# A change to a kernel

A Trainium2 kernel in raw Bass. Each change is traced through the code before it is run; then its result is given, and at the end why.

## The kernel

This version passes the check below. Parts that the changes do not touch are left out, as marked.

~~~python
import concourse.bass as bass
from concourse import mybir
from contextlib import ExitStack
def bass_gnn_then_top1_ffn(
    nc: bass.Bass,
    x: bass.AP,
    src: bass.AP,
    dst: bass.AP,
    edge_weight: bass.AP,
    gnn_w: bass.AP,
    gate_w: bass.AP,
    gate_b: bass.AP,
    w1: bass.AP,
    b1: bass.AP,
    w2: bass.AP,
    b2: bass.AP,
    out: bass.AP,
):
    f32 = mybir.dt.float32
    i32 = mybir.dt.int32
    u32 = mybir.dt.uint32
    ALU = mybir.AluOpType
    ACT = mybir.ActivationFunctionType
    AX = mybir.AxisListType
    P = 128
    N, D = x.shape
    E = src.shape[0]
    NE = gate_w.shape[1]
    F = w1.shape[2]
    KD = D // P
    KF = F // P
    EPS = 1e-5
    FLT_MAX = 3.4028234663852886e38
    BLOCKS = -(-N // P)
    LASTROWS = N - (BLOCKS - 1) * P
    GB = 7
    GROUPS = BLOCKS // GB
    assert GROUPS * GB == BLOCKS and GROUPS % 2 == 0 and GROUPS >= 6
    TILES = -(-E // P)
    TC = -(-(TILES + BLOCKS - 1) // P)
    STEPS = TC * P
    FULLT = E // P
    TAILE = E - FULLT * P
    U = 16
    ITER = STEPS // U
    CHAINS = 4
    assert STEPS % U == 0 and (TC - 1) * P <= FULLT and BLOCKS <= P and TAILE > 0
    SPLIT = 4
    PIECES = 11
    PACE = 4
    DUMP = N
    ACCR = 99
    ACCROWS = P * ACCR
    assert ACCROWS >= max(N + P, BLOCKS * P) and ACCR % PIECES == 0 and N * D % (P * (PIECES - 1)) == 0
    CAP = max(1, -(-5 * N // (4 * NE)))
    SLOTS = -(-CAP // 512) * 512
    QT = 4
    QUADS = SLOTS // (QT * P)
    XW = D + 4
    RSTD, NMR, PRB, TOK = D, D + 1, D + 2, D + 3
    TRASH = NE * SLOTS
    assert QUADS % 2 == 0 and NE % 2 == 0
    acc = [nc.dram_tensor(f"acc{c}", (ACCROWS, D), f32).ap() for c in range(CHAINS)]
    support_dram = nc.dram_tensor("support_dram", (BLOCKS * P, D), f32).ap()
    buf = nc.dram_tensor("buf", (TRASH, XW), f32).ap()
    ctx = ExitStack()
    with ctx:
        def sb(name, shape, dt=f32):
            return ctx.enter_context(nc.sbuf_tensor(name, shape, dt))
        def sem(name):
            return ctx.enter_context(nc.semaphore(name))
        big = sb("big", [P, BLOCKS * XW])
        work = sb("work", [P, 12288])
        cols = sb("cols", [P, STEPS, 3])
        pre = sb("pre", [P, 5120])
        def view(region, at, *shape):
            size = 1
            for n in shape:
                size *= n
            v = region[:, at:at + size]
            if len(shape) == 2:
                v = v.rearrange("p (a b) -> p a b", a=shape[0])
            if len(shape) == 3:
                v = v.rearrange("p (a b c) -> p a b c", a=shape[0], b=shape[1])
            return v, at + size
        S, _ = view(big, 0, BLOCKS, D)
        xr, _ = view(big, 0, BLOCKS, XW)
        hT, at = view(big, 0, 2 * KF, QT * P)
        fin_rows, at = view(big, at, 2 * QT, XW)
        fxn, at = view(big, at, QT, D)
        fxT, at = view(big, at, 2 * KD, QT * P)
        res, at = view(big, at, 2 * QT, D)
        guard, at = view(big, at, 6, D)
        masks, at = view(big, at, 2, D)
        masks = masks.bitcast(i32)
        assert at <= BLOCKS * XW
        srcR, at = view(work, 0, TC, P)
        dstR, at = view(work, at, TC, P)
        dstS, at = view(work, at, TC, P)
        wR, at = view(work, at, TC, P)
        OH, at = view(work, at, TC, 2 * P)
        btab = work[0:1, at:at + STEPS].bitcast(i32)
        bpack = work[0:1, at + STEPS:at + STEPS + STEPS // 4].bitcast(i32)
        bpart = work[0:1, 0:STEPS // 2].bitcast(i32).rearrange("a (n k) -> a n k", n=2)
        assert at + STEPS + STEPS // 4 <= 12288
        msg, at = view(work, 0, 8, D)
        gsb, at = view(work, at, 4, P)
        ohw, at = view(work, at, 4, P)
        eqs, at = view(work, at, 4, P)
        junk, at = view(work, at, 2, P)
        w1s, at = view(work, 0, 2 * KD, F)
        w2s, at = view(work, at, 2 * KF, D)
        b2s, at = view(work, at, 2, D)
        assert at <= 12288
        xin, at = view(pre, 0, 2 * GB, D)
        xTs, at = view(pre, at, 2 * KD, P)
        rxn, at = view(pre, 0, 2, D)
        rxT, at = view(pre, at, 2 * KD, P)
        assert at <= 5120
        iota_i = sb("iota_i", [P, STEPS])
        ident = sb("ident", [P, P])
        ones = sb("ones", [P, P])
        before = sb("before", [P, P])
        dump_before = sb("dump_before", [P, P])
        dump_col = sb("dump_col", [P, 1])
        trash_col = sb("trash_col", [P, 1])
        tvals = sb("tvals", [P, TC])
        tokp1 = sb("tokp1", [P, BLOCKS])
        valid = sb("valid", [P, BLOCKS])
        zero = sb("zero", [P, 3 * D])
        Ws = sb("Ws", [P, KD, D])
        gws = sb("gws", [P, KD, NE])
        gbs = sb("gbs", [P, NE])
        b1s = sb("b1s", [P, NE, KF])
        scan_keep = sb("scan_keep", [P, NE, GB + 1])
        hi_i = sb("hi_i", [P, 2, TC], i32)
        keys = sb("keys", [P, 3, TC])
        late = sb("late", [P, 2])
        flag_f = sb("flag_f", [P, 1])
        flag_i = sb("flag_i", [P, 1], i32)
        brow = sb("brow", [P, 2, P])
        colring = sb("colring", [P, 2, 8, 3])
        dups = sb("dups", [P, 8])
        idxr = sb("idxr", [P, 8], u32)
        idxd = sb("idxd", [P, 1], u32)
        stats = sb("stats", [P, 2, GB, 6])
        mv = sb("mv", [P, 2, GB, 2])
        ve = sb("ve", [P, 2, GB])
        sd = sb("sd", [P, 2, GB])
        rs = sb("rs", [P, 2, GB])
        lg = sb("lg", [P, 2, GB, NE])
        pr = sb("pr", [P, 2, GB, NE])
        cand = sb("cand", [P, GB, NE])
        small = sb("small", [P, 8, GB])
        ohx = sb("ohx", [P, NE, GB + 1])
        cum = sb("cum", [P, NE, GB + 1])
        pos = sb("pos", [P, GB, NE])
# ... lines 158 to 164 left out
        ps = ctx.enter_context(nc.psum_tensor("ps", [P, 8, 512], f32))
        HB = (0, 1, 2, 7)
# ... lines 167 to 169 left out
        s_w = sem("s_w")
        s_gate = sem("s_gate")
        s_xin = [sem(f"s_xin{i}") for i in range(2)]
        s_xtail = sem("s_xtail")
        s_chain = [sem(f"s_chain{c}") for c in range(CHAINS)]
        s_bufz = sem("s_bufz")
        v_step = sem("v_step")
        s_late = sem("s_late")
# ... lines 178 to 180 left out
        s_selread = sem("s_selread")
        s_tables = sem("s_tables")
        s_var = sem("s_var")
        s_sd = sem("s_sd")
# ... lines 185 to 188 left out
        s_S = sem("s_S")
        s_col = sem("s_col")
        s_srow = sem("s_srow")
        s_eq = sem("s_eq")
# ... lines 193 to 211 left out
        s_graph = sem("s_graph")
        s_ld = [sem(f"s_ld{i}") for i in range(4)]
        s_sum = [sem(f"s_sum{i}") for i in range(4)]
        s_xr = sem("s_xr")
        r_var = sem("r_var")
        r_sd = sem("r_sd")
        r_rs = sem("r_rs")
        r_xn = sem("r_xn")
        r_xt = sem("r_xt")
        r_xts = sem("r_xts")
        r_lg = sem("r_lg")
        r_l = sem("r_l")
        r_ex = sem("r_ex")
        r_cum = sem("r_cum")
        r_pos = sem("r_pos")
        r_slot = sem("r_slot")
        s_disp = sem("s_disp")
        s_base = sem("s_base")
        s_routed = sem("s_routed")
        s_total = sem("s_total")
        s_live = sem("s_live")
        s_ew = [sem(f"s_ew{i}") for i in range(2)]
        s_rows = [sem(f"s_rows{i}") for i in range(2)]
        f_xn = sem("f_xn")
        f_xt = sem("f_xt")
        f_xts = sem("f_xts")
        f_h = sem("f_h")
        f_hs = sem("f_hs")
        f_y = sem("f_y")
        f_yread = sem("f_yread")
        f_res = sem("f_res")
        f_idx = sem("f_idx")
        f_v = sem("f_v")
        s_out = [sem(f"s_out{i}") for i in range(2)]
        block = ctx.enter_context(nc.Block())
        def since(eng, semaphore, count):
            if isinstance(count, int) and count <= 0:
                return
            eng.wait_ge(semaphore, count)
        def turns(eng, n, body):
            body(0)
            with eng.Fori(1, n - 1) as it:
                body(it)
            body(n - 1)
        def edge_rows(a, shift=0):
            n = (TC - 1) * P * P
            return a[0:n].rearrange("(c p e) -> p c e", p=P, e=P)
        x_groups = x[0:(GROUPS - 1) * GB * P, :].rearrange("(g j p) d -> g p j d", j=GB, p=P)
        LASTG = GROUPS - 1
        @block.sync
        def _(sp):
            sp.dma_start(Ws[:, :, :], gnn_w.rearrange("(k p) n -> p k n", p=P)).then_inc(s_w, 16)
            def load_edges():
                tabs = [(src, srcR.bitcast(i32)), (dst, dstR.bitcast(i32)), (edge_weight, wR)]
                sp.wait_ge(s_pad, 4)
                tail0 = (TC - 1) * P
                rows = FULLT - tail0
                for i, (a, r) in enumerate(tabs):
                    sp.dma_start(r[:, 0:TC - 1, :], edge_rows(a)).then_inc(s_edge[i], 16)
                    sp.dma_start(r[0:rows, TC - 1, :],
                                 a[tail0 * P:FULLT * P].rearrange("(p e) -> p e", e=P)).then_inc(s_edge[i], 16)
                    sp.dma_start(r[rows:rows + 1, TC - 1, 0:TAILE],
                                 a[FULLT * P:E].rearrange("(p e) -> p e", p=1)).then_inc(s_edge[i], 16)
                sh = dstS.bitcast(i32)
                sp.dma_start(sh[0:1, 0, 1:P], dst[0:P - 1].rearrange("(p e) -> p e", p=1)).then_inc(s_edge[3], 16)
                sp.dma_start(sh[1:P, 0, :], dst[P - 1:P * P - 1].rearrange("(p e) -> p e", e=P)).then_inc(s_edge[3], 16)
                sp.dma_start(sh[:, 1:TC - 1, :],
                             dst[P * P - 1:(TC - 1) * P * P - 1].rearrange("(c p e) -> p c e", p=P, e=P))\
                  .then_inc(s_edge[3], 16)
                sp.dma_start(sh[0:rows, TC - 1, :],
                             dst[tail0 * P - 1:FULLT * P - 1].rearrange("(p e) -> p e", e=P)).then_inc(s_edge[3], 16)
                sp.dma_start(sh[rows:rows + 1, TC - 1, 0:TAILE],
                             dst[FULLT * P - 1:E - 1].rearrange("(p e) -> p e", p=1)).then_inc(s_edge[3], 16)
            def load_x(it):
                for h in range(2):
                    last = isinstance(it, int) and 2 * it + h == LASTG
                    since(sp, s_xt, (it * 2 + h - 1) * GB)
                    if not last:
                        sp.dma_start(xin[:, h * GB:(h + 1) * GB, :],
                                     x_groups[bass.ds(it * 2 + h, 1), :, :, :].rearrange("a p j d -> p (a j) d"))\
                          .then_inc(s_xin[h], 16)
                        continue
                    at = LASTG * GB * P
                    sp.dma_start(xin[:, h * GB:(h + 1) * GB - 1, :],
                                 x[at:at + (GB - 1) * P, :].rearrange("(j p) d -> p j d", p=P)).then_inc(s_xin[h], 16)
                    sp.dma_start(xin[0:LASTROWS, (h + 1) * GB - 1, :], x[N - LASTROWS:N, :]).then_inc(s_xtail, 16)
                    sp.dma_start(xin[LASTROWS:P, (h + 1) * GB - 1, :], zero[0:P - LASTROWS, 0:D]).then_inc(s_xtail, 16)
            sp.wait_ge(s_const, 1)
            load_x(0)
            load_edges()
            with sp.Fori(1, GROUPS // 2 - 1) as it:
                load_x(it)
            load_x(GROUPS // 2 - 1)
            sp.dma_start(gws[:, :, :], gate_w.rearrange("(k p) n -> p k n", p=P)).then_inc(s_gate, 16)
            sp.dma_start(gbs[:, :], gate_b.rearrange("(a n) -> a n", a=1).to_broadcast([P, NE])).then_inc(s_gate, 16)
            flat = buf.rearrange("r w -> (r w)").rearrange("(p q f) -> p q f", p=P, f=TRASH * XW // P // 65)
            sp.dma_start(flat, zero[:, 0:flat.shape[2]].rearrange("p (a f) -> p a f", a=1)
                         .to_broadcast([P, 65, flat.shape[2]])).then_inc(s_bufz, 16)
            with nc.allow_non_contiguous_dma(reason="expert biases by column, once"):
                sp.dma_start(b1s[:, :, :], b1.rearrange("e (f p) -> p e f", p=P)).then_inc(s_gate, 16)
            sp.wait_ge(s_graph, 1)
            def load_expert(e, h):
                sp.dma_start(w1s[:, h * KD:(h + 1) * KD, :],
                             w1[bass.ds(e, 1), :, :].rearrange("a (k p) f -> p (a k) f", p=P)).then_inc(s_ew[h], 16)
                sp.dma_start(w2s[:, h * KF:(h + 1) * KF, :],
                             w2[bass.ds(e, 1), :, :].rearrange("a (k p) d -> p (a k) d", p=P)).then_inc(s_ew[h], 16)
                sp.dma_start(b2s[:, h, :], b2[bass.ds(e, 1), :].to_broadcast([P, D])).then_inc(s_ew[h], 16)
            load_expert(0, 0)
            for q in range(GROUPS + 4):
                if q >= 4:
                    g = q - 4
                    sp.wait_ge(s_xr, g + 1)
                    rows = GB if g < LASTG else GB - 1
                    sp.dma_start(out[g * GB * P:(g * GB + rows) * P, :].rearrange("(j p) d -> p j d", p=P),
                                 xr[:, g * GB:g * GB + rows, 0:D]).then_inc(s_base, 16)
                if q < GROUPS:
                    sp.dma_start(xr[:, q * GB:(q + 1) * GB, 0:D],
                                 acc[0][q * GB * P:(q + 1) * GB * P, :].rearrange("(j p) d -> p j d", p=P))\
                      .then_inc(s_ld[q % 4], 16)
            sp.dma_start(out[N - LASTROWS:N, :], xr[0:LASTROWS, BLOCKS - 1, 0:D]).then_inc(s_base, 16)
            sp.wait_ge(s_routed, 1)
            def ffn_loads(pair):
                for q in range(2 * QUADS):
                    n = pair * (2 * QUADS) + q
                    since(sp, f_res, (n - 1) * QT)
                    row = n * (QT * P)
                    sp.dma_start(fin_rows[:, (q % 2) * QT:(q % 2 + 1) * QT, :],
                                 buf[bass.ds(row, QT * P), :].rearrange("(i p) w -> p i w", p=P))\
                      .then_inc(s_rows[q % 2], 16)
                    if q == 0:
                        since(sp, f_res, pair * (2 * QUADS * QT))
                        load_expert(pair * 2 + 1, 1)
                    if q == QUADS and not (isinstance(pair, int) and pair == NE // 2 - 1):
                        sp.wait_ge(f_res, pair * (2 * QUADS * QT) + QUADS * QT)
                        load_expert(pair * 2 + 2, 0)
            turns(sp, NE // 2, ffn_loads)
        @block.gpsimd
        def _(pool):
            pool.memset(zero[:, :], 0.0).then_inc(s_const, 1)
            c = TC - 1
            pool.iota(srcR.bitcast(i32)[:, c, :], pattern=[[1, P]], base=DUMP, channel_multiplier=0).then_inc(s_pad, 1)
            pool.memset(dstR.bitcast(i32)[:, c, :], N - 1).then_inc(s_pad, 1)
            pool.memset(dstS.bitcast(i32)[:, c, :], N - 1).then_inc(s_pad, 1)
            pool.memset(wR[:, c, :], 0.0).then_inc(s_pad, 1)
            pool.memset(dstS.bitcast(i32)[0:1, 0, 0:1], 0).then_inc(s_const, 1)
            pool.memset(ones[:, :], 1.0).then_inc(s_const, 1)
            pool.memset(ident[:, :], 0.0).then_inc(s_const, 1)
            pool.memset(scan_keep[:, :, :], 1.0).then_inc(s_const, 1)
            pool.iota(iota_i[:, :], pattern=[[1, STEPS]], base=0, channel_multiplier=0,
                      allow_small_or_imprecise_dtypes=True).then_inc(s_const, 1)
            pool.iota(tvals[:, :], pattern=[[P, TC]], base=0, channel_multiplier=1,
                      allow_small_or_imprecise_dtypes=True).then_inc(s_const, 1)
            pool.iota(tokp1[:, :], pattern=[[P, BLOCKS]], base=1, channel_multiplier=1,
                      allow_small_or_imprecise_dtypes=True).then_inc(s_const, 1)
            pool.iota(dump_col[:, :], pattern=[[0, 1]], base=DUMP, channel_multiplier=1,
                      allow_small_or_imprecise_dtypes=True).then_inc(s_const, 1)
            pool.iota(trash_col[:, :], pattern=[[0, 1]], base=TRASH, channel_multiplier=1,
                      allow_small_or_imprecise_dtypes=True).then_inc(s_const, 1)
            pool.iota(dump_before[:, :], pattern=[[0, P]], base=DUMP, channel_multiplier=1,
                      allow_small_or_imprecise_dtypes=True).then_inc(s_const, 1)
            pool.wait_ge(s_const, 11)
            pool.affine_select(out=ident[:, :], in_=ident[:, :], compare_op=ALU.not_equal, fill=1.0, base=0,
                               pattern=[[-1, P]], channel_multiplier=1).then_inc(s_const, 1)
            pool.affine_select(out=before[:, :], in_=ones[:, :], compare_op=ALU.is_gt, fill=0.0, base=0,
                               pattern=[[1, P]], channel_multiplier=-1).then_inc(s_const, 1)
            pool.affine_select(out=dump_before[:, :], in_=dump_before[:, :], compare_op=ALU.is_gt, fill=0.0, base=0,
                               pattern=[[-1, P]], channel_multiplier=1).then_inc(s_const, 1)
            pool.memset(scan_keep[:, :, 0:1], 0.0).then_inc(s_const, 1)
            tail = (ACCROWS - N) * D // P
            flat_x = x.rearrange("r d -> (r d)").rearrange("(q p f) -> q p f", p=P, q=PIECES - 1)
            flat_0 = acc[0][0:N, :].rearrange("r d -> (r d)").rearrange("(q p f) -> q p f", p=P, q=PIECES - 1)
            for n in range(PIECES):
                for a in range(CHAINS):
                    count = n * CHAINS + a
                    if 0 < count * PACE <= BLOCKS:
                        pool.wait_ge(s_xt, count * PACE)
                    if a:
                        rows = acc[a][n * ACCROWS // PIECES:(n + 1) * ACCROWS // PIECES, :]
                        pool.dma_start(rows.rearrange("(p q r) d -> p q (r d)", p=P, r=3),
                                       zero[:, :].rearrange("p (a f) -> p a f", a=1)
                                       .to_broadcast([P, ACCR // PIECES // 3, 3 * D])).then_inc(s_chain[a], 16)
                    elif n < PIECES - 1:
                        pool.dma_start(flat_0[n, :, :], flat_x[n, :, :]).then_inc(s_chain[0], 16)
                    else:
                        pool.dma_start(acc[0][N:ACCROWS, :].rearrange("r d -> (r d)").rearrange("(p f) -> p f", p=P),
                                       zero[:, 0:tail]).then_inc(s_chain[0], 16)
                    if count == SPLIT * 2 * GB // PACE - 1:
                        pool.wait_ge(s_late, 1)
                        pool.partition_all_reduce(late[:, 1:2], late[:, 0:1], P, bass.bass_isa.ReduceOp.add)\
                            .then_inc(s_latesum, 1)
            def add_rows(a, col, rows, done):
                pool.sem_inc(s_taken, 1)
                pool.indirect_dma_start(out=acc[a], out_offset=bass.IndirectOffsetOnAxis(ap=col, axis=0),
                                        in_=rows, in_offset=None, compute_op=ALU.add).then_inc(done, 16)
            pool.wait_ge(s_tables, 1)
            is_sorted = pool.value_load(flag_i[0:1, 0:1], min_val=0, max_val=1)
            with pool.If(is_sorted > 0):
                def scatter(it):
                    for k in range(U):
                        s = it * U + k
                        pool.wait_ge(s_msg, s + 1)
                        pool.wait_ge(s_idx, s + 1)
                        pool.wait_ge(s_chain[k % CHAINS], (it * (U // CHAINS) + k // CHAINS + PIECES) * 16)
                        add_rows(k % CHAINS, idxr[:, k % 8:k % 8 + 1], msg[:, k % 8, :], s_chain[k % CHAINS])
                turns(pool, ITER, scatter)
                for a in range(CHAINS):
                    pool.wait_ge(s_chain[a], 16 * (PIECES + STEPS // CHAINS))
                pool.nop().then_inc(s_graph, 1)
            with pool.Else():
                pool.wait_ge(s_S, BLOCKS)
                for a in range(CHAINS):
                    pool.wait_ge(s_chain[a], 16 * PIECES)
                pool.dma_start(support_dram.rearrange("(j p) d -> p j d", p=P), S[:, :, :]).then_inc(u_sup, 16)
                pool.wait_ge(u_sup, 16)
                pool.nop().then_inc(u_turn, 1)
                with pool.Fori(0, STEPS) as s:
                    pool.wait_ge(u_col, s + 1)
                    pool.sem_inc(s_taken, 1)
                    pool.indirect_dma_start(out=msg[:, 1, :], out_offset=None, in_=support_dram,
                                            in_offset=bass.IndirectOffsetOnAxis(ap=idxd[:, 0:1], axis=0))\
                        .then_inc(u_rows, 16)
                    pool.wait_ge(u_msg, s + 1)
                    add_rows(0, idxr[:, 0:1], msg[:, 0, :], u_sent)
                    pool.wait_ge(u_sent, s * 16 + 16)
                    pool.sem_inc(u_turn, 1)
                pool.nop().then_inc(s_graph, 1)
            for w in range(GROUPS + 6):
                for stage in range(CHAINS, 0, -1):
                    q = w - stage
                    if not 0 <= q < GROUPS:
                        continue
                    if stage == 1:
                        pool.wait_ge(s_ld[q % 4], 16 * (q // 4 + 1))
                    else:
                        pool.wait_ge(s_sum[q % 4], 16 * ((CHAINS - 1) * (q // 4) + stage - 1))
                    if stage == CHAINS:
                        pool.nop().then_inc(s_xr, 1)
                        continue
                    pool.dma_start(xr[:, q * GB:(q + 1) * GB, 0:D],
                                   acc[stage][q * GB * P:(q + 1) * GB * P, :].rearrange("(j p) d -> p j d", p=P),
                                   accum_op=ALU.add).then_inc(s_sum[q % 4], 16)
                q = w - 6
                if q < 0:
                    continue
                if q == 0:
                    pool.wait_ge(s_bufz, 16)
                pool.wait_ge(r_slot, q + 1)
                for j in range(q * GB, (q + 1) * GB):
                    pool.indirect_dma_start(out=buf, out_offset=bass.IndirectOffsetOnAxis(ap=slots[:, j:j + 1], axis=0),
                                            in_=xr[:, j, :], in_offset=None, bounds_check=TRASH - 1,
                                            oob_is_err=False).then_inc(s_disp, 16)
            pool.wait_ge(s_disp, 16 * BLOCKS)
            pool.wait_ge(s_base, 16 * (GROUPS + 1))
            pool.nop().then_inc(s_routed, 1)
            def send(pair):
                for q in range(2 * QUADS):
                    n = pair * (2 * QUADS) + q
                    for i in range(QT):
                        pool.wait_ge(f_res, n * QT + i + 1)
                        pool.sem_inc(s_taken, 1)
                        pool.indirect_dma_start(out=out, out_offset=bass.IndirectOffsetOnAxis(ap=fidx[:, q % 2, i:i + 1], axis=0),
                                                in_=res[:, (q % 2) * QT + i, :], in_offset=None,
                                                bounds_check=N - 1, oob_is_err=False).then_inc(s_out[q % 2], 16)
            turns(pool, NE // 2, send)
            for h in range(2):
                pool.wait_ge(s_out[h], 16 * NE * QUADS * QT // 2)
        @block.vector
        def _(dve):
            chain = [0]
            def link(ins):
                chain[0] += 1
                ins.then_inc(v_step, 1)
                dve.wait_ge(v_step, chain[0])
            srcI, dstI, dstSI = (a.bitcast(i32) for a in (srcR, dstR, dstS))
            def norm_stats(rows, h, var_ready):
                for j in range(GB):
                    nc.vector.bn_stats(stats[:, h, j, :], rows(j))
                dve.drain()
                for j in range(GB):
                    nc.vector.bn_aggr(mv[:, h, j, :], stats[:, h, j, :])
                dve.drain()
                nc.vector.tensor_scalar(ve[:, h, :], mv[:, h, :, 1], EPS, None, ALU.add).then_inc(var_ready, 1)
            def norm_x(it):
                for h in range(2):
                    dve.wait_ge(s_xin[h], it * 16 + 16)
                    if isinstance(it, int) and 2 * it + h == LASTG:
                        dve.wait_ge(s_xtail, 32)
                    norm_stats(lambda j: xin[:, h * GB + j, :], h, s_var)
                    dve.wait_ge(s_sd, it * 2 + h + 1)
                    nc.vector.reciprocal(rs[:, h, :], sd[:, h, :])
                    dve.drain()
                    for j in range(GB):
                        nc.vector.tensor_scalar(xin[:, h * GB + j, :], xin[:, h * GB + j, :], mv[:, h, j, 0:1],
                                                rs[:, h, j:j + 1], ALU.subtract, ALU.mult).then_inc(s_xn, 1)
            def edge_tables():
                dve.wait_ge(s_const, 15)
                for i in range(3):
                    dve.wait_ge(s_edge[i], 48)
                dve.wait_ge(s_edge[3], 80)
                nc.vector.tensor_scalar(hi_i[:, 0, :], dstI[:, :, P - 1], 7, None, ALU.arith_shift_right)
                link(nc.vector.tensor_scalar(hi_i[:, 1, :], dstSI[:, :, 0], 7, None, ALU.arith_shift_right))
                nc.vector.tensor_copy(keys[:, 0:2, :], hi_i[:, :, :])
                nc.vector.tensor_copy(srcR[:, :, :], srcI[:, :, :])
                nc.vector.tensor_copy(dstR[:, :, :], dstI[:, :, :])
                link(nc.vector.tensor_copy(dstS[:, :, :], dstSI[:, :, :]))
                nc.vector.tensor_scalar(valid[:, :], tokp1[:, :], float(N), None, ALU.is_le)
                link(nc.vector.tensor_tensor(OH[:, :, 0:P], dstS[:, :, :], dstR[:, :, :], ALU.is_gt))
                nc.vector.tensor_reduce(late[:, 0:1], OH[:, :, 0:P], AX.XY, ALU.add).then_inc(s_late, 1)
                dve.wait_ge(s_latesum, 1)
                link(nc.vector.tensor_scalar(flag_f[:, :], late[:, 1:2], 0.0, None, ALU.is_equal))
                nc.vector.tensor_copy(flag_i[:, :], flag_f[:, :])
                nc.vector.scalar_tensor_tensor(keys[:, 2, :], keys[:, 0, :], flag_f[:, 0:1], tvals[:, :], ALU.mult, ALU.add)
                link(nc.vector.scalar_tensor_tensor(keys[:, 1, :], keys[:, 1, :], flag_f[:, 0:1], tvals[:, :],
                                                    ALU.mult, ALU.add))
                link(nc.vector.tensor_scalar(keys[:, 1, :], keys[:, 1, :], 1.0, None, ALU.subtract))
                for c in range(TC):
                    n = 2 * P if c < TC - 1 else P
                    link(nc.vector.tensor_scalar(OH[:, c, 0:n], iota_i[:, c * P:c * P + n], keys[:, 1, c:c + 1], None, ALU.is_gt))
                    nc.vector.scalar_tensor_tensor(OH[:, c, 0:n], iota_i[:, c * P:c * P + n], keys[:, 2, c:c + 1],
                                                   OH[:, c, 0:n], ALU.is_le, ALU.mult).then_inc(s_oh, 1)
            norm_x(0)
            with dve.Fori(1, SPLIT) as it:
                norm_x(it)
            edge_tables()
            with dve.Fori(SPLIT, GROUPS // 2 - 1) as it:
                norm_x(it)
            norm_x(GROUPS // 2 - 1)
            for c in range(TC):
                dve.wait_ge(s_sel, c + 1)
                bank = ps[:, 1 + c % 2, :]
                i0 = c * P
                nc.vector.tensor_copy(cols[:, i0:i0 + P, 0], bank[:, 0:P])
                nc.vector.tensor_copy(cols[:, i0:i0 + P, 2], bank[:, 2 * P:3 * P])
                link(nc.vector.scalar_tensor_tensor(brow[:, c % 2, :], bank[:, 3 * P:4 * P], -1.0, iota_i[:, i0:i0 + P],
                                                    ALU.mult, ALU.add))
                nc.vector.tensor_copy(btab[0:1, i0:i0 + P], brow[0:1, c % 2, :])
                nc.vector.scalar_tensor_tensor(cols[:, i0:i0 + P, 1], brow[:, c % 2, :], float(-P), bank[:, P:2 * P],
                                               ALU.mult, ALU.add).then_inc(s_selread, 1)
            dve.wait_ge(s_selread, TC)
            quad = btab[0:1, :].rearrange("a (n k) -> a n k", k=4)
            link(nc.vector.tensor_copy(bpack[0:1, :], quad[:, :, 0]))
            for k in range(1, 4):
                link(nc.vector.tensor_scalar(bpart[0:1, k % 2, :], quad[:, :, k], 7 * k, None, ALU.logical_shift_left))
                link(nc.vector.tensor_tensor(bpack[0:1, :], bpack[0:1, :], bpart[0:1, k % 2, :], ALU.bitwise_or))
            nc.vector.memset(ohx[:, :, 0:1], 0.0).then_inc(s_tables, 1)
            is_sorted = dve.value_load(flag_i[0:1, 0:1], min_val=0, max_val=1)
            with dve.If(is_sorted > 0):
                dve.wait_ge(s_S, BLOCKS)
                def take_cols(half, n):
                    nc.vector.tensor_copy(colring[:, half, :, :], cols[:, bass.ds(n * 8, 8), :]).then_inc(s_col, 1)
                take_cols(0, 0)
                def edges(it):
                    last = isinstance(it, int) and it == ITER - 1
                    for k in range(U):
                        s = it * U + k
# ... lines 567 to 571 left out
                        if c == 0:
                            dve.wait_ge(s_col, it * 2 + half + 1)
                        src_c, dst_c, w_c = (colring[:, half, c, n:n + 1] for n in range(3))
                        dve.wait_ge(s_srow, s + 1)
# ... lines 576 to 586 left out
                        nc.vector.tensor_scalar(idxr[:, c:c + 1], dups[:, c:c + 1], src_c, dump_col[:, 0:1],
                                                ALU.max, ALU.min).then_inc(s_idx, 1)
                turns(dve, ITER, edges)
            with dve.Else():
                dve.wait_ge(s_S, BLOCKS)
                with dve.Fori(0, STEPS) as s:
                    dve.wait_ge(u_turn, s + 1)
                    nc.vector.tensor_copy(idxd[:, 0:1], cols[:, bass.ds(s, 1), 1])
# ... lines 595 to 604 left out
            dve.wait_ge(s_graph, 1)
            dve.wait_ge(s_gate, 48)
            def norm_group(q, h):
                    dve.wait_ge(s_xr, q + 1)
                    norm_stats(lambda j: xr[:, bass.ds(q * GB + j, 1), 0:D].rearrange("p a d -> p (a d)"), h, r_var)
                    dve.wait_ge(r_sd, q + 1)
                    group = lambda c: xr[:, bass.ds(q * GB, GB), c]
                    nc.vector.reciprocal(rs[:, h, :], sd[:, h, :])
                    dve.drain()
                    nc.vector.tensor_copy(group(RSTD), rs[:, h, :])
                    nc.vector.scalar_tensor_tensor(small[:, 0, :], mv[:, h, :, 0], -1.0, rs[:, h, :], ALU.mult, ALU.mult)
                    dve.drain()
                    nc.vector.tensor_copy(group(NMR), small[:, 0, :])
                    nc.vector.tensor_copy(group(TOK), tokp1[:, bass.ds(q * GB, GB)]).then_inc(r_rs, 1)
            norm_group(0, 0)
            def route(it):
                for h in range(2):
# ... lines 622 to 624 left out
                    group = lambda c: xr[:, bass.ds(q * GB, GB), c]
                    wide = lambda a: a.rearrange("p (j a) -> p j a", a=1).to_broadcast([P, GB, NE])
                    over_j = lambda a: a.rearrange("p (a e) -> p a e", a=1).to_broadcast([P, GB, NE])
                    dve.wait_ge(r_lg, (q + 1) * GB)
                    logit = ps[:, 6 + h, 0:GB * NE].rearrange("p (j e) -> p j e", e=NE)
# ... lines 630 to 684 left out
            dve.drain()
            nc.vector.tensor_tensor(live[:, :, :], ps[0:1, 5, 0:NE].rearrange("a (e q) -> a e q", q=1).to_broadcast([1, NE, QUADS]),
                                    live_bit[:, :, 0:1].rearrange("a q k -> a k q").to_broadcast([1, NE, QUADS]), ALU.is_gt)
            dve.drain()
            nc.vector.tensor_tensor(live[:, :, :], live[:, :, :],
                                    live_bit[:, :, 1:2].rearrange("a q k -> a k q").to_broadcast([1, NE, QUADS]), ALU.mult)
            dve.drain()
            nc.vector.tensor_reduce(live_sum[:, :], live[:, :, :], AX.X, ALU.add)
# ... lines 693 to 697 left out
            def take_xT(n, h):
                dve.wait_ge(f_xt, n + 1)
                nc.vector.tensor_copy(fxT[:, h * KD:(h + 1) * KD, :], ps[:, 3:3 + KD, :]).then_inc(f_xts, 1)
            take_xT(0, 0)
            def finish(pair):
                last = isinstance(pair, int) and pair == NE // 2 - 1
                holds = dve.value_load(live_pack[0:1, bass.ds(pair, 1)], min_val=0, max_val=(1 << 2 * QUADS) - 1)
                for q in range(2 * QUADS):
                    n = pair * (2 * QUADS) + q
# ... lines 707 to 714 left out
                    if q % QUADS == 0:
                        dve.wait_ge(s_ew[q // QUADS], pair * 48 + 48)
                    with dve.If(((holds >> q) & 1) > 0):
                        for i in range(QT):
                            y = n * QT + i
# ... lines 720 to 736 left out
                            nc.vector.tensor_tensor(res[:, h * QT + i, :], r, row[:, 0:D], ALU.add).then_inc(f_res, 1)
                    with dve.Else():
                        dve.drain().then_inc(f_yread, QT)
                        dve.drain().then_inc(f_res, QT)
            turns(dve, NE // 2, finish)
        @block.scalar
        def _(act):
            def root(g, h, var_ready, done):
                act.wait_ge(var_ready, g + 1)
                nc.scalar.activation(sd[:, h, :], ve[:, h, :], ACT.Sqrt).then_inc(done, 1)
            root(0, 0, s_var, s_sd)
            def take_xT(n, r):
                act.wait_ge(s_xt, n + 1)
                since(act, s_sp, n - 1)
                nc.scalar.activation(xTs[:, r * KD:(r + 1) * KD, :],
                                     ps[:, 4 + r, 0:D].rearrange("p (k n) -> p k n", k=KD), ACT.Copy).then_inc(s_xts, 1)
# ... lines 753 to 767 left out
            turns(act, GROUPS // 2, support)
            act.wait_ge(s_tables, 1)
            is_sorted = act.value_load(flag_i[0:1, 0:1], min_val=0, max_val=1)
            with act.If(is_sorted > 0):
                def take_g(s, r):
                    act.wait_ge(s_g, s + 1)
                    since(act, s_m, s - 3)
                    nc.scalar.activation(gsb[:, r, :], ps[:, 4 + r % 2, 0:P], ACT.Copy)\
                        .then_inc(s_gs, 1)
                take_g(0, 0)
                def rows(it):
                    last = isinstance(it, int) and it == ITER - 1
                    for k in range(U):
                        s = it * U + k
                        if not (last and k == U - 1):
                            take_g(s + 1, (k + 1) % 4)
                        act.wait_ge(s_m, s + 1)
                        if not isinstance(s, int) or s >= 8:
                            act.wait_ge(s_chain[k % CHAINS], (it * (U // CHAINS) + k // CHAINS + PIECES - 1) * 16)
                        nc.scalar.activation(msg[:, k % 8, :], ps[:, 6 + k % 2, 0:D], ACT.Copy).then_inc(s_msg, 1)
                turns(act, ITER, rows)
            with act.Else():
                with act.Fori(0, STEPS) as s:
                    act.wait_ge(u_m, s + 1)
                    nc.scalar.activation(msg[:, 0, :], ps[:, 4, 0:D], ACT.Copy).then_inc(u_msg, 1)
                act.nop()
            def exponents(q, h):
                act.wait_ge(r_l, q + 1)
                nc.scalar.activation(lg[:, h, :, :], lg[:, h, :, :], ACT.Exp).then_inc(r_ex, 1)
# ... lines 797 to 801 left out
                    def norm(j):
                        n = q * GB + j
                        r = (h * GB + j) % 2
                        since(act, r_xt, n - 1)
                        if not (isinstance(n, int) and n < 2):
                            act.sem_inc(a_taken, 1)
                        row = lambda lo, hi: xr[:, bass.ds(n, 1), lo:hi].rearrange("p a d -> p (a d)")
                        nc.scalar.activation(rxn[:, r, :], row(0, D), ACT.Identity, bias=row(NMR, NMR + 1),
                                             scale=row(RSTD, RSTD + 1)).then_inc(r_xn, 1)
# ... lines 811 to 828 left out
            def norm_quad(n, turn, h):
                act.wait_ge(s_rows[h], turn * 16 + 16)
                for i in range(QT):
                    if i == 0:
                        since(act, f_xt, n)
                    row = fin_rows[:, h * QT + i, :]
                    nc.scalar.activation(fxn[:, i, :], row[:, 0:D], ACT.Identity, bias=row[:, NMR:NMR + 1],
                                         scale=row[:, RSTD:RSTD + 1]).then_inc(f_xn, 1)
            norm_quad(0, 0, 0)
            def hidden(pair):
                last = isinstance(pair, int) and pair == NE // 2 - 1
                holds = act.value_load(live_pack[0:1, bass.ds(pair, 1)], min_val=0, max_val=(1 << 2 * QUADS) - 1)
                for q in range(2 * QUADS):
                    n = pair * (2 * QUADS) + q
                    ahead = not (last and q == 2 * QUADS - 1)
                    with act.If(((holds >> q) & 1) > 0):
                        for f in range(KF):
                            act.wait_ge(f_h, n * KF + f + 1)
# ... lines 847 to 850 left out
                            nc.scalar.activation(hT[:, (q % 2) * KF + f, :], ps[:, HB[f % 4], :], ACT.Relu,
                                                 bias=b1s[:, bass.ds(e, 1), f]).then_inc(f_hs, 1)
                            if f == 3 and ahead:
                                norm_quad(n + 1, pair * QUADS + (q + 1) // 2, (q + 1) % 2)
                    with act.Else():
                        act.drain().then_inc(f_hs, KF)
                        if ahead:
# ... lines 858 to 861 left out
        def _(pe):
            pe.wait_ge(s_const, 15)
            pe.wait_ge(s_w, 16)
            def x_transpose(it, p):
                n = it * (2 * GB) + p
                p %= 2 * GB
                pe.wait_ge(s_xn, n + 1)
                since(pe, s_xts, n - 1)
                for k in range(KD):
                    last = nc.tensor.transpose(ps[:, 4 + p % 2, k * P:(k + 1) * P], xin[:, p, k * P:(k + 1) * P], ident[:, :])
                last.then_inc(s_xt, 1)
            x_transpose(0, 0)
            def support(it):
                for p in range(2 * GB):
                    n = it * (2 * GB) + p
                    if not (isinstance(it, int) and n == BLOCKS - 1):
                        x_transpose(it, p + 1)
                    pe.wait_ge(s_xts, n + 1)
                    since(pe, s_S, n - 1)
                    for k in range(KD):
                        last = nc.tensor.matmul(ps[:, 6 + p % 2, 0:D], xTs[:, p % 2 * KD + k, :], Ws[:, k, :],
                                                start=k == 0, stop=k == KD - 1)
                    last.then_inc(s_sp, 1)
            turns(pe, GROUPS // 2, support)
            for c in range(TC):
                pe.wait_ge(s_oh, c + 1)
                since(pe, s_selread, c - 1)
                for n, table in enumerate((srcR, dstR, wR, None)):
                    for t in ([c - 1] if c else []) + [c]:
                        rows = table[:, t, :] if table is not None else tvals[:, t:t + 1].to_broadcast([P, P])
                        last = nc.tensor.matmul(ps[:, 1 + c % 2, n * P:(n + 1) * P], rows,
                                                OH[:, t, (c - t) * P:(c - t + 1) * P],
                                                start=t == max(c - 1, 0), stop=t == c)
                last.then_inc(s_sel, 1)
            pe.wait_ge(s_tables, 1)
            pe.wait_ge(s_S, BLOCKS)
            is_sorted = pe.value_load(flag_i[0:1, 0:1], min_val=0, max_val=1)
            with pe.If(is_sorted > 0):
                def src_row(it, k):
                    s = it * U + k
                    half, c = k // 8 % 2, k % 8
                    if c == 0:
                        pe.wait_ge(s_col, it * 2 + k // 8 + 1)
                    since(pe, s_eq, s - 3)
                    nc.tensor.transpose(ps[:, k % 4, 0:P],
                                        colring[:, half, c, 0:1].to_broadcast([P, P]), ident[:, :]).then_inc(s_srow, 1)
                def g_of(s, r):
                    pe.wait_ge(s_ohw, s + 1)
                    since(pe, s_gs, s - 1)
                    nc.tensor.matmul(ps[:, 4 + r % 2, 0:P], ohw[:, r, :], eqs[:, r, :],
                                     start=True, stop=True).then_inc(s_g, 1)
# ... lines 913 to 915 left out
                def steps(it):
                    last = isinstance(it, int) and it == ITER - 1
                    for k in range(U):
                        s = it * U + k
                        if k % 4 == 0:
                            packed = pe.value_load(bpack[0:1, bass.ds(it * (U // 4) + k // 4, 1)], min_val=0,
                                                   max_val=(1 << 28) - 1)
                        if not (last and k + 3 >= U):
                            src_row(it, k + 3)
# ... lines 925 to 930 left out
                        nc.tensor.matmul(ps[:, 6 + k % 2, 0:D], gsb[:, k % 4, :],
                                         S[:, bass.ds(b, 1), :].rearrange("p a d -> p (a d)"),
                                         start=True, stop=True).then_inc(s_m, 1)
                turns(pe, ITER, steps)
            with pe.Else():
                with pe.Fori(0, STEPS) as s:
                    pe.wait_ge(u_col, s + 1)
                    nc.tensor.transpose(ps[:, 0, 0:P], colring[:, 0, 0, 0:1].to_broadcast([P, P]), ident[:, :])\
                        .then_inc(u_srow, 1)
                    pe.wait_ge(u_idx, s + 1)
                    pe.wait_ge(u_rows, s * 16 + 16)
                    nc.tensor.matmul(ps[:, 4, 0:D], eqs[:, 0, :], msg[:, 1, :], start=True, stop=True).then_inc(u_m, 1)
                pe.nop()
            pe.wait_ge(s_gate, 48)
            pe.wait_ge(s_graph, 1)
            def positions(q):
                pe.wait_ge(r_cum, q + 1)
                count = ps[:, 5, 0:NE * GB].rearrange("p (e j) -> p e j", e=NE)
                nc.tensor.matmul(count, before[:, :], ohx[:, :, 1:GB + 1], start=True, stop=False)
                nc.tensor.matmul(count, ones[:, :], cum[:, :, 0:GB], start=False, stop=True).then_inc(r_pos, 1)
# ... lines 951 to 953 left out
                    def transpose(j):
                        n = q * GB + j
                        r = (h * GB + j) % 2
                        pe.wait_ge(r_xn, n + 1)
                        since(pe, r_xts, n - 1)
                        for k in range(KD):
                            last = nc.tensor.transpose(ps[:, r, k * P:(k + 1) * P], rxn[:, r, k * P:(k + 1) * P], ident[:, :])
                        last.then_inc(r_xt, 1)
# ... lines 962 to 981 left out
            def quad_T(n):
                since(pe, f_xts, n)
                for i in range(QT):
                    pe.wait_ge(f_xn, n * QT + i + 1)
                    for k in range(KD):
                        last = nc.tensor.transpose(ps[:, 3 + k, i * P:(i + 1) * P], fxn[:, i, k * P:(k + 1) * P], ident[:, :])
                last.then_inc(f_xt, 1)
            quad_T(0)
            def layers(pair):
                last_pair = isinstance(pair, int) and pair == NE // 2 - 1
                holds = pe.value_load(live_pack[0:1, bass.ds(pair, 1)], min_val=0, max_val=(1 << 2 * QUADS) - 1)
                for q in range(2 * QUADS):
                    n = pair * (2 * QUADS) + q
# ... lines 995 to 997 left out
                    if q % QUADS == 0:
                        pe.wait_ge(s_ew[e], pair * 48 + 48)
                    with pe.If(((holds >> q) & 1) > 0):
                        for f in range(KF):
                            since(pe, f_hs, n * KF + f - 3)
# ... lines 1003 to 1009 left out
                        for i in range(QT):
# ... lines 1011 to 1015 left out
                            last.then_inc(f_y, 1)
                    with pe.Else():
                        pe.drain().then_inc(f_h, KF)
                        if ahead:
# ... lines 1020 to 1022 left out
_INS = ['x', 'src', 'dst', 'edge_weight', 'L0_gnn_W', 'L0_ffn_gate_w', 'L0_ffn_gate_b', 'L0_ffn_w1', 'L0_ffn_b1',
        'L0_ffn_w2', 'L0_ffn_b2']
def kernel(**inputs):
# ... lines 1026 to 1031 left out
    for name in _INS:
        a = _np.ascontiguousarray(inputs[name])
        arrays[f"in_{name}_dram"] = a
        args.append(nc.dram_tensor(f"in_{name}_dram", a.shape, _mybir.dt.from_np(a.dtype), kind="ExternalInput").ap())
    shape = inputs["x"].shape
    args.append(nc.dram_tensor("out_0_dram", shape, _mybir.dt.float32, kind="ExternalOutput").ap())
    bass_gnn_then_top1_ffn(nc, *args)
# ... lines 1039 to 1041 left out
~~~

## The check

Each version is built for the chip and then run in the instruction-level simulator with its race detector on. The run must end, and the outputs must be finite and agree with the reference within bounds. A version can fail by a data race, a semaphore race, a deadlock, NaN or inf, wrong values, a read of memory that it has not written, or a refusal by the build. The simulator fills memory that was never written with NaN and refuses most reads of bytes that still belong to an earlier tile.

## Change 1, to the kernel above

~~~diff
--- before.py
+++ after.py
@@ -47,7 +47,7 @@
     assert STEPS % U == 0 and (TC - 1) * P <= FULLT and BLOCKS <= P and TAILE > 0
     SPLIT = 4
     PIECES = 11
-    PACE = 4
+    PACE = 3
     DUMP = N
     ACCR = 99
     ACCROWS = P * ACCR
@@ -59,7 +59,9 @@
     XW = D + 4
     RSTD, NMR, PRB, TOK = D, D + 1, D + 2, D + 3
     TRASH = NE * SLOTS
-    assert QUADS % 2 == 0 and NE % 2 == 0
+    BUF_PARTS = 13
+    BUF_RUN = 512
+    assert QUADS % 2 == 0 and NE % 2 == 0 and TRASH * XW % (P * BUF_PARTS * BUF_RUN) == 0
     acc = [nc.dram_tensor(f"acc{c}", (ACCROWS, D), f32).ap() for c in range(CHAINS)]
     support_dram = nc.dram_tensor("support_dram", (BLOCKS * P, D), f32).ap()
     buf = nc.dram_tensor("buf", (TRASH, XW), f32).ap()
@@ -304,11 +306,19 @@
             load_x(GROUPS // 2 - 1)
             sp.dma_start(gws[:, :, :], gate_w.rearrange("(k p) n -> p k n", p=P)).then_inc(s_gate, 16)
             sp.dma_start(gbs[:, :], gate_b.rearrange("(a n) -> a n", a=1).to_broadcast([P, NE])).then_inc(s_gate, 16)
-            flat = buf.rearrange("r w -> (r w)").rearrange("(p q f) -> p q f", p=P, f=TRASH * XW // P // 65)
-            sp.dma_start(flat, zero[:, 0:flat.shape[2]].rearrange("p (a f) -> p a f", a=1)
-                         .to_broadcast([P, 65, flat.shape[2]])).then_inc(s_bufz, 16)
-            with nc.allow_non_contiguous_dma(reason="expert biases by column, once"):
-                sp.dma_start(b1s[:, :, :], b1.rearrange("e (f p) -> p e f", p=P)).then_inc(s_gate, 16)
+            flat = buf.rearrange("r w -> (r w)").rearrange("(n p q f) -> n p q f", n=BUF_PARTS, p=P, f=BUF_RUN)
+            def clear_slots(n):
+                sp.dma_start(flat[n, :, :, :], zero[:, 0:BUF_RUN].rearrange("p (a f) -> p a f", a=1)
+                             .to_broadcast([P, flat.shape[2], BUF_RUN])).then_inc(s_bufz, 16)
+            sp.wait_ge(s_tables, 1)
+            is_sorted = sp.value_load(flag_i[0:1, 0:1], min_val=0, max_val=1)
+            with sp.If(is_sorted > 0):
+                for n in range(BUF_PARTS):
+                    sp.wait_ge(s_col, 2 + n * (2 * ITER // BUF_PARTS))
+                    clear_slots(n)
+            with sp.Else():
+                for n in range(BUF_PARTS):
+                    clear_slots(n)
             sp.wait_ge(s_graph, 1)
             def load_expert(e, h):
                 sp.dma_start(w1s[:, h * KD:(h + 1) * KD, :],
@@ -454,7 +464,7 @@
                 if q < 0:
                     continue
                 if q == 0:
-                    pool.wait_ge(s_bufz, 16)
+                    pool.wait_ge(s_bufz, 16 * BUF_PARTS)
                 pool.wait_ge(r_slot, q + 1)
                 for j in range(q * GB, (q + 1) * GB):
                     pool.indirect_dma_start(out=buf, out_offset=bass.IndirectOffsetOnAxis(ap=slots[:, j:j + 1], axis=0),
~~~

### Trace

1. The diff, in order.
 - `PACE` goes from 4 to 3: the Pool waits on `s_xt`, and the position of the `s_late`/`partition_all_reduce` step.
 - New constants `BUF_PARTS = 13` and `BUF_RUN = 512`, with a divisibility assert on `TRASH * XW`.
 - In the sync block, the single zero fill of `buf` (one `s_bufz` increment of 16) becomes 13 fills. They sit behind `sp.wait_ge(s_tables, 1)`, a `value_load` of `flag_i` and an If/Else. The If arm waits on `s_col`.
 - The same hunk removes the `with nc.allow_non_contiguous_dma` block with the `b1s` load and its `.then_inc(s_gate, 16)`.
 - The Pool wait on `s_bufz` becomes `16 * BUF_PARTS`, which is 208.

2. Sizes. `ACCR = 99` gives `ACCROWS = 12672`. With `BLOCKS * P <= 12672`, `BLOCKS` a multiple of 14 and `N + P <= 12672`, a consistent case is `BLOCKS = 98`, `GROUPS = 14`. The shapes are not printed. With D = 256 and NE = 8, N near 12500 gives `CAP` about 1954, `SLOTS = 2048`, `QUADS = 4`, `TRASH = 16384` and `XW = 260`. These values are used below as the likely case.

3. `PACE = 3`. Can Pool and DVE block each other around `s_late`? The special count is `SPLIT * 2 * GB // PACE - 1 = 56 // 3 - 1 = 17`, where before it was 13. On the way there Pool waits on `s_xt` at 3, 6, ..., and at count 17 on 51. DVE runs `norm_x(0)` to `norm_x(3)`, so 56 blocks are normalised before `edge_tables`, and PE can transpose 54 of them. 51 is at most 54, so Pool reaches `s_late`. DVE then increments `s_late` and waits on `s_latesum`, which Pool gives. Count 18 wants 54, which is met too. Later waits reach 96 at count 32 (99 exceeds 98 and is skipped), and DVE is past `edge_tables` by then. Count 17 lies in the 44 trips of the loops, so the reduce is issued exactly once. No cycle here.

4. Shape of the fills. `TRASH * XW = 4259840`. 13 * 128 * 512 = 851968, and 4259840 / 851968 = 5, so the assert holds and `flat.shape[2] = 5`. Each `flat[n]` is [128, 5, 512], and the source is `zero[:, 0:512]` broadcast to [128, 5, 512]. `zero` has 3 * 256 = 768 columns, so 512 fits. The 13 parts cover all of `buf`: n = 0 starts at element 0, n = 6 at 1966080 in elements / 327680 per part, and n = 12 is the last. The arithmetic of the part size needs a correction.

5. Correction of step 4: one part holds 4259840 / 13 = 327680 elements, which is 128 * 5 * 512. The divisor in the assert is 128 * 13 * 512 = 851968, with quotient 5, as stated. Part 6 starts at 1966080 and part 12 ends at 4259840. Coverage is complete and disjoint, so the fills do not overlap one another.

6. Who writes `zero` and `flag_i` before these reads? `zero` is written by the Pool memset with `s_const`. `sp.wait_ge(s_const, 1)` is the first wait in the sync stream; with that memset first on Pool, whose increments can come from other memsets only in later instructions, the fill at `s_tables` is far behind in any case, since DVE waited for `s_const` 15. `flag_i` is written in `edge_tables`, followed by several `link` waits and then the `s_tables` increment on the `ohx` memset. The sync wait on `s_tables` orders the load.

7. Can the new `s_tables` wait close a cycle? The sync queue has by then issued all of `load_x`, the edge loads, `gws` and `gbs`. DVE needs `s_const`, `s_xin`, `s_xtail`, `s_sd`, `s_edge`, `s_latesum`, `v_step`, `s_sel` and `s_selread` to reach `s_tables`, and none depends on a sync instruction after the wait. It is met.

8. The `s_col` waits: `2 + n * (2 * ITER // 13)`. `take_cols` increments `s_col` once per eight steps, for 2 * ITER in total. One call is visible and the rest are in the left-out part of `edges`; the PE wait `it * 2 + k // 8 + 1` needs 2 * ITER at the end. The `work` assert bounds TC: 928 * TC at most 12288, so TC is at most 13 and `ITER = 8 * TC` at most 104. For TC = 13 the waits are 2, 18, ..., 194 against 208. In general 2 + 12 * floor(2 * ITER / 13) stays below 2 * ITER once ITER is moderately large: TC = 8 gives ITER 64, step 9, last wait 110 against 128. The waits are met, and the count only rises. In the unsorted arm there are no such waits.

9. `s_bufz`: 13 DMAs of 16 each give 208, and the only visible wait is for 208. The Trainium skill's DMA page warns that DMAs sharing a semaphore make intermediate values ambiguous; waiting for the full total leaves no ambiguity. Dispatch to `buf` stands behind it on Pool, so the zero fill against scatter order holds.

10. The removed block. Who else writes `b1s` or completes `s_gate`? Before the change three loads increment it: `gws` 16, `gbs` 16, `b1s` 16, total 48. After the change only `gws` and `gbs` remain, total 32. No `+` line of the diff restores the `b1s` load; the hunk header 11 to 19 lines matches five removed and thirteen added, so nothing is hidden in it. The printed lines of the other blocks contain no increment of `s_gate`.

11. The waits on it are unchanged: `dve.wait_ge(s_gate, 48)` after `dve.wait_ge(s_graph, 1)`, and `pe.wait_ge(s_gate, 48)` before `pe.wait_ge(s_graph, 1)`. With a final value of 32 neither passes. PE arrives after the edge phase, and DVE after `s_graph`. Neither arm of the flag avoids them.

12. What follows: DVE never runs `norm_group(0, 0)`, so `r_var` stays 0 and no routing happens. Pool stops at `r_slot >= 1` when w = 6. `s_routed` never rises, so sync stops before `ffn_loads`. All engines stand.

13. Would the unwritten `b1s` be read first? Its reader is the Relu in `hidden`, whose `f_h` waits need PE in `layers`. PE is stuck before that, so a NaN or an unwritten read cannot come earlier. Could a race come earlier? Steps 3 to 9 found each new access ordered. The left-out lines of `route`, `edges` and `hidden` were untouched by the diff and do not decide this.

14. Weighing. The fault is certain on every schedule: `s_gate` ends at 32 and two engines wait for 48. The missing bias data is second and never reached. The forecast is a hang.

Verdict before the run: it deadlocks (chance of passing: 2 in 100).

### Result

The version deadlocked.

~~~text
DeadlockException: Deadlock detected!
simulate(): machine quiescent with 9 timeline(s) still parked — deadlock:
  The program has branches, so an instruction said to be still to come may never run.
  Core 0: PE is stuck at I-10200 (EventSemaphore, just before kernel.py:970): s_gate (Sem107) is 32 and must be >= 48. Everything found on this core that adds to it has run; SP I-107 (DMACopy, kernel.py:308) is the last in program order.
  Core 0: DVE is stuck at I-2899 (EventSemaphore, just before kernel.py:498): s_gate (Sem107) is 32 and must be >= 48. Everything found on this core that adds to it has run; SP I-107 (DMACopy, kernel.py:308) is the last in program order.
  Core 0: SP is stuck at I-179 (DMACopy, kernel.py:335): s_xr (Sem161) is 3 and must be >= 4. PL I-999 (EventSemaphore, just before kernel.py:460) would add 1, but comes 14 instructions after I-978, where PL is stuck; 10 more instructions would add to it.
  Core 0: PL is stuck at I-978 (RegisterMove, just before kernel.py:470): r_slot (Sem173) is 0 and must be >= 1. DVE I-2990 (TensorScalarPtr, kernel.py:687) would add 1, but comes 85 instructions after I-2899, where DVE is stuck; 5 more instructions would add to it.
  Core 0: ACT is stuck at I-6157 (Activation, kernel.py:756): r_var (Sem162) is 0 and must be >= 1. DVE I-2916 (TensorScalarPtr, kernel.py:503) would add 1, 
~~~

## Trying a fix

Steps 10 and 11 found this fault. PE and DVE park with `s_gate` at 32 against 48: only the `gws` and `gbs` loads remain. The `b1s` load must return with its 16, since lowering the waits would leave the Relu bias unwritten.

~~~diff
--- before.py
+++ after.py
@@ -307,4 +307,6 @@
             sp.dma_start(gws[:, :, :], gate_w.rearrange("(k p) n -> p k n", p=P)).then_inc(s_gate, 16)
             sp.dma_start(gbs[:, :], gate_b.rearrange("(a n) -> a n", a=1).to_broadcast([P, NE])).then_inc(s_gate, 16)
+            with nc.allow_non_contiguous_dma(reason="expert biases by column, once"):
+                sp.dma_start(b1s[:, :, :], b1.rearrange("e (f p) -> p e f", p=P)).then_inc(s_gate, 16)
             flat = buf.rearrange("r w -> (r w)").rearrange("(n p q f) -> n p q f", n=BUF_PARTS, p=P, f=BUF_RUN)
             def clear_slots(n):
~~~

Three loads of 16 bring `s_gate` to 48, the total both engines wait for, and `b1s` is filled before its Relu reader. The load has its own tensor and stands before the `s_tables` wait, so it depends on nothing new. In the message Pool is already past the wait for 208 on `s_bufz`, so the split fills have completed. What remains is a fault in routing or the expert layers that the hang hid, which seems unlikely. Chance of passing: 94 in 100.

The patched version passed the check.

The pass confirms that restoring the `b1s` load cures the hang and that routing and the expert layers hid no second fault; the patched version was not run on a chip. It keeps `PACE = 3` and the 13 paced fills, gives up none of the change and adds no wait. The load now stands before the fills instead of after them.

## Why change 1 failed

A `wait_ge` above the sum of all increments can never be met, as the code shows. Before the change the `b1s` load protected these lines twice: it completed the total that both waits ask for, and it filled the bias that the Relu in `hidden` reads. A chip would be harmed too: the code gives it the same unsatisfiable wait, which the Trainium skill's page on hangs lists as a usual cause.

The trace in hindsight. The forecast of a hang was right, and steps 10 and 11 decided it.

Step 12 is partly false: "`s_routed` never rises, so sync stops before `ffn_loads`". SP stops earlier, in the output loop, at `sp.wait_ge(s_xr, g + 1)` with g = 3. By w = 6 Pool has raised `s_xr` for q = 0, 1 and 2 only. Its Pool stop at `r_slot` matches the message.

Pool's arrival at `r_slot` shows that the `s_late` exchange and the wait on `s_bufz` were passed. That the version was built and run settles the asserts.

Step 2 guessed the shapes, and steps 3 to 5 used them. Step 8 rested partly on left-out lines of `edges`. Step 13's unwritten `b1s` is the second harm of the removed load; the patched version does not have it.

To carry over. When a change drops an instruction that increments a semaphore, add up the increments left on that semaphore against every wait on it, and look for the readers of what the instruction wrote.
